# A change to a kernel

A Trainium2 kernel in raw Bass. Each change is traced through the code before it is run; then its result is given, and at the end why.

## The inputs

From the reference program:

~~~python
kernel_name = 'mk_xattn_ffn_d1_seqx_r4_0aba3b'
~~~

The reference program's inputs, by name, type and shape:

~~~text
x: float32 [32, 128, 256]
ctx_1024: float32 [32, 128, 256]
L0_xattn_Wq: float32 [256, 256]
L0_xattn_bq: float32 [256]
L0_xattn_Wk: float32 [256, 256]
L0_xattn_bk: float32 [256]
L0_xattn_Wv: float32 [256, 256]
L0_xattn_bv: float32 [256]
L0_xattn_Wd: float32 [256, 256]
L0_xattn_bd: float32 [256]
L0_ffn_w_red: float32 [256, 16]
L0_ffn_wg: float32 [8, 16]
L0_ffn_W1: float32 [8, 256, 512]
L0_ffn_b1: float32 [8, 512]
L0_ffn_W2: float32 [8, 512, 256]
L0_ffn_b2: float32 [8, 256]
~~~

## The kernel

This version passes the check below. Parts that the changes do not touch are left out, as marked.

~~~python
import concourse.bass as bass
from concourse import mybir
from contextlib import ExitStack
P = 128
C = 256
NH = 16
HD = C // NH
NT = 32
NTOK = NT * P
NE = 8
HID = 512
NG = 16
KC = C // P
KH = HID // P
MIX = 3
NS = NT + NE - 1 - MIX
NSP = NS + 1
NL = NE + 1
EXT = C + NL
NB_ = EXT
RS = EXT + 1
ROW = EXT + 2
RX = ROW
EPS = 1e-5
W1W = KC * HID + KH
NB = P // NH
NC_ = NB // 2
NG_ = NH
W3 = 3 * HD
XR = 14
XC = 4
CR = 5
RB = 6
YR = 4
LAGSB = 4
NH2 = NT // 2
R1 = 20
NH1 = R1 // 2
S1 = (R1 * P - NE * (P - 1)) // P + 1
S2 = NS - S1
S2P = S2 + 1
WHOLE = S2 - MIX
UNITS = WHOLE + 2 * MIX
HALF = P // 2
MIX_AT = NS - 3 - MIX
FAR = 64.0 * P
ROUND = 1.5 * 2.0 ** 23 * P
LAST = NT + 9
FIRST = NT + 2
HOLD = NT - CR
ROUTE = R1 + 7
SLOTS_AT = {t: (t - FIRST,) for t in range(FIRST, LAST + 1)}
NEXT = LAST + 1 - FIRST
MATRIX_AT = (21, 23, 25, 27, 27, 29, 29, 31, 31, 32, 32, 33, 33, 33, 34, 34)
B2_IN = 35
B2_PARTS = 2
STEADY = FIRST + 2
FILLS = {7: 10, 32: 5, 33: 5, 35: 6}
FILLS_ROWS = 8
SECOND_AT = NEXT + 6
INVERSE_IN = (NEXT + 3, NEXT + 4)
ROWS_FIRST = 2
TAKEN_AT = 2
MOMENTS_HELD = FIRST
DOUBLE = 3
TAKEN_BY_SCALAR = (6, 7, 8, 9, 10, 11)
SCORES_AT = NEXT + 1
LATE_UP = {NEXT - 1: (1,), NEXT: (3,), NEXT + 1: (5,), NEXT + 2: (7,), NEXT + 3: (9,), NEXT + 4: (11,)}
LATE_TURNED = {NEXT - 1: (2,), NEXT: (4,), NEXT + 1: (6,), NEXT + 2: (8,), NEXT + 3: (10,), NEXT + 5: (13,)}
BLOCKS_STEADY, BLOCKS_ROUTING, BLOCKS_DRAIN = 3, 4, 2
TURNED_FIRST = (7, *range(NT, STEADY))
OUTPUT_FIRST = range(NT, STEADY)
PAD_FIRST = range(ROUTE + 1, NT)
SELR = NH2 + 2
SCANNED = 3
RV_COUNTS = SCANNED + 2
PIECES = (("gsub", R1), ("rv_a", RV_COUNTS), ("rv_a", RV_COUNTS + 5), ("rv_a", RV_COUNTS + 8), ("rv_a", RV_COUNTS + 12),
          ("selk_a", 1), ("selk_a", 2))
SEMS = ("ld_xx ld_cc ld_x0 ld_x1 ld_x2 ld_c0 ld_c1 st_q0 st_q1 ld_q0 ld_q1 st_r0 st_r1 st_r2 st_r3 st_r4 ld_wq ld_wkv ld_wd ld_wo ld_g ld_gr ld_gt ld_b ld_bd "
        "ld_bc ld_w1 ld_w2 ld_b2 filled ident iotas const cp mask4 pad0 nmax gpow ctr0 ctr gmm gate gx gxs "
        "wqs wTq gsq nr2 wide qq kv kvad qad xb kx pad qk mx lsub exp sm rsm norm tr_a axv axs pvo oT wd x2 nb gm gsub "
        "scaled score st0 va0 va1 ve rs oh cnt rv selr selp selk invmm texp idg ids yo yb "
        "oh_a cnt_a cnt_r rv_a selr_a selp_a selk_a invmm_a texp_a idg_a taken_a "
        "gat0 gat1 gat2 gat3 gat4 gat5 xg sca0 sca1 sca2 sca3 w1s w1a gT gsum rsc up hid htr second gtr gel down").split()
def live(t):
    return 0 <= t < NT
def slotted(s):
    return 0 <= s < NS
def mixed(s):
    return MIX_AT <= s < MIX_AT + MIX
def column(s):
    return s if s < MIX_AT else s + NS - MIX_AT - MIX if mixed(s) else s - MIX
def units(s):
    return [S1 + WHOLE + 2 * (s - MIX_AT) + h for h in range(2)] if mixed(s) else [column(s)]
def build(nc, x, xc, wkvT, wqT, wdT, Wd, bkvq, bd, bd_col, w_redT, wgT_in, wg, W1b, W2, b2, out):
    f32, bf16, i32 = mybir.dt.float32, mybir.dt.bfloat16, mybir.dt.int32
    ALU, ACT, AX = mybir.AluOpType, mybir.ActivationFunctionType, mybir.AxisListType.X
    qkv_scr = nc.dram_tensor("qkv_scr", [NT // 2, P, NH, 2, W3], f32, kind="Internal").ap()
    row_scr = nc.dram_tensor("row_scr", [NTOK, ROW], f32, kind="Internal").ap()
    es = ExitStack()
    with es:
        def sb(name, shape, dt=f32):
            return es.enter_context(nc.sbuf_tensor(name, shape, dt))
        S = {n: es.enter_context(nc.semaphore(n)) for n in SEMS}
        w1b = sb("w1b", [P, NE, W1W])
        b2b = sb("b2b", [P, NE * C])
        w1f = w1b[:, :, :].rearrange("p e n -> p (e n)")
        w2 = sb("w2", [P, NE * KH * C])
        wA = sb("wA", [P, KC * (3 * C + NL)])
# ... lines 110 to 134 left out
        qsum = sb("qsum", [P, KC])
        qkv = [sb(f"qkv{k}", [P, NH, 2, W3]) for k in range(2)]
        ql = [sb(f"ql{k}", [P, NH, 2, W3]) for k in range(2)]
        pad = sb("pad", [P, 3, 4 * C])
        x0 = sb("x0", [P, 2 * NH * P])[:, :]
        kx = x0[:, 0:2 * NG_ * NC_ * HD].rearrange("p (k n) -> p k n", k=2)
# ... lines 141 to 156 left out
        def bank(name):
            return es.enter_context(nc.psum_tensor(name, [P, 512], f32))
# ... lines 159 to 161 left out
        def fl(t):
            return t[:, :, :].rearrange("p a b -> p (a b)")
# ... lines 164 to 179 left out
        ids = sb("ids", [P, NSP], i32)
        texp = sb("texp", [P, S1 + UNITS], i32)
        ohe = oh[:, :, :].rearrange("p n e -> p e n")
        ohe_a = oh[:, 0:R1, :].rearrange("p n e -> p e n")
        def early(o, *shape):
            t = r0[:, o:o + (shape[0] if len(shape) == 1 else shape[0] * shape[1])]
            return t if len(shape) == 1 else t.rearrange("p (a b) -> p a b", b=shape[1])
        def late(o, *shape):
            t = x1[:, o:o + (shape[0] if len(shape) == 1 else shape[0] * shape[1])]
            return t if len(shape) == 1 else t.rearrange("p (a b) -> p a b", b=shape[1])
        selr_a = [r0[:, 768 * k:768 * (k + 1)].bitcast(bf16)[:, 0:P * NH1].rearrange("p (r n) -> p r n", r=P)
                  for k in range(2)]
        selk_a = [r0[:, 1536 + 320 * k:1856 + 320 * k].bitcast(bf16)[:, 0:3 * S1 * NH1]
                  .rearrange("p (w k n) -> p w k n", w=3, k=S1) for k in range(2)]
        key_a, top_a, inc_a, gtm_a = early(2176, R1, NE), early(2368, R1), early(2400, NE, R1), early(2592, NE, R1)
        pre_a = early(2176, NE, R1)
# ... lines 196 to 198 left out
        posr_a, posk_a = (early(3568 + 16 * k, 16).bitcast(bf16)[:, 0:R1] for k in range(2))
        tcmp_a, tsum_a, inv2_a = early(3600, S1, NE), early(3744, S1), early(3768, S1)
        selr = [x0[:, 1152 * k:1152 * (k + 1)].bitcast(bf16).rearrange("p (r n) -> p r n", n=SELR)[:, :, 0:NH2]
                for k in range(2)]
        selk = [x0[:, 2304 + 720 * k:3024 + 720 * k].bitcast(bf16)[:, 0:3 * S2P * NH2]
                .rearrange("p (w k n) -> p w k n", w=3, k=S2P) for k in range(2)]
        key, top, inc = late(0, NT - R1, NE), late(96, NT - R1), late(128, NE, NT)
# ... lines 206 to 209 left out
        exc, slot, lim = late(704, NE, NT), late(960, NE, NT), late(1216, NE, NT)
        pos, rnd = late(1472, NT), late(1504, NT)
        posr, posk = (late(1696 + 16 * k, 16).bitcast(bf16)[:, 0:NT] for k in range(2))
        tcmp, tsum, here = late(1728, UNITS, NE), late(2080, UNITS), late(2304, UNITS, NE)
        inv, emp, inv2 = (late(2112 + 32 * k, S2) for k in range(3))
        gr = [r0[:, k * ROW:(k + 1) * ROW] for k in range(RB)]
        yo = [r0[:, RB * ROW + k * C:RB * ROW + (k + 1) * C] for k in range(YR)]
        w1s = [r1[:, k * W1W:(k + 1) * W1W] for k in range(2)]
        hT = [wA[:, k * HID:(k + 1) * HID].rearrange("p (k c) -> p k c", k=KH) for k in range(2)]
        gT = [wA[:, 2 * HID + k * C:2 * HID + (k + 1) * C].rearrange("p (a c) -> p a c", a=KC) for k in range(2)]
        xg = [r0[:, RB * ROW + (YR + 1 + k) * C:RB * ROW + (YR + 2 + k) * C] for k in range(2)]
        yb = [r0[:, RB * ROW + YR * C:RB * ROW + (YR + 1) * C], r1[:, 2 * W1W:2 * W1W + C]]
        gsum = [sb(f"gsum{k}", [P, 1])[:, :] for k in range(2)]
        rsc = [sb(f"rsc{k}", [P, 1])[:, :] for k in range(2)]
        bH = [bKV, bL]
        second1 = [x0[:, W1W * j:W1W * (j + 1)] for j in range(MIX)]
        first_bias = [x0[:, W1W * MIX + KH * j:W1W * MIX + KH * (j + 1)] for j in range(MIX)]
        second2 = [fl(xt)[:, KH * C * j:KH * C * (j + 1)] for j in range(MIX)]
        def spread(in_):
            return in_.unsqueeze(2).broadcast_to((P, NG_, NC_, HD))
        def quarter(t):
            return t.rearrange("p (g c i) -> p g c i", g=NG_, c=NC_)
        mask_k = mask4[:, :].unsqueeze(1).unsqueeze(3).broadcast_to((P, NG_, NC_, HD))
        def sync_setup(eng):
            eng.dma_start(wT[:, :, 2 * C:3 * C], wqT).then_inc(S["ld_wq"], 16)
            eng.dma_start(wT[:, :, 0:2 * C], wkvT).then_inc(S["ld_wkv"], 16)
            eng.dma_start(bqkv[:, :, :].rearrange("p k c -> p (k c)"), bkvq.broadcast_to((P, 3 * C))
                          ).then_inc(S["ld_b"], 16)
        def sync_setup_output(eng):
            eng.dma_start(wst, Wd.rearrange("(a p) c -> p a c", p=P)).then_inc(S["ld_wo"], 16)
            eng.dma_start(wD[:, :, 0:C], wdT).then_inc(S["ld_wd"], 16)
            eng.dma_start(bdb[:, 0:C], bd.rearrange("(o n) -> o n", o=1).broadcast_to((P, C))).then_inc(S["ld_bd"], 16)
            eng.dma_start(bdm, bd_col).then_inc(S["ld_bc"], 16)
        def expert(eng, m):
            n = m % NE
            if m < NE:
                eng.dma_start(w1b[:, n, :], W1b[n]).then_inc(S["ld_w1"], 16)
            else:
                eng.dma_start(w2[:, n * KH * C:(n + 1) * KH * C], W2[n]).then_inc(S["ld_w2"], 16)
        def sync_x(eng, n):
            if n < NT:
                if n >= XR:
                    eng.wait_ge(S["x2"], n - XR + 2)
                eng.dma_start(xt[:, n % XR:n % XR + 2, 0:C], x[n // 2]).then_inc(S[f"ld_x{n // 2 % 3}"], 16)
        def sync_xc(eng, c):
            if c < NT:
                if c >= XC:
                    eng.wait_ge(S["qq"], c - XC + 2)
                eng.dma_start(xcT[:, c % XC:c % XC + 2, :, :], xc[c // 2]).then_inc(S[f"ld_c{c // 2 % 2}"], 16)
        def sync_inputs(eng):
            eng.wait_ge(S["ld_xx"], 16)
            sync_xc(eng, 2)
            sync_x(eng, 2)
            eng.wait_ge(S["ld_x0"], 16)
            sync_setup_output(eng)
            sync_x(eng, 4)
        def sync_row(eng, g):
            if live(g):
                eng.wait_ge(S["nb"], g + 1)
                eng.wait_ge(S["score"], g + 1)
                eng.dma_start(row_scr[g * P:(g + 1) * P, :], cat[g % CR][:, 0:ROW]).then_inc(S[f"st_r{g % CR}"], 16)
        def sync_matrices(eng, t):
            for m in range(2 * NE):
                if MATRIX_AT[m] == t:
                    expert(eng, m)
        def sync_attention(eng):
            sync_inputs(eng)
            for t in range(LAST + 2):
                p = t // 2
                if live(t) and t % 2 == 1:
                    eng.wait_ge(S["qad"], t + 1)
                    eng.dma_start(qkv_scr[p], qkv[p % 2][:, :, :, :]).then_inc(S[f"st_q{p % 2}"], 16)
                    sync_xc(eng, t + 3)
                    sync_x(eng, t + 5)
                    sync_matrices(eng, t)
                sync_row(eng, t - 10)
                if live(t) and t % 2 == 1:
                    eng.wait_ge(S[f"st_q{p % 2}"], (p // 2 + 1) * 16)
                    if p > 1:
                        eng.wait_ge(S["kx"], t - 3)
                        eng.wait_ge(S["pad"], t - 3)
                    for h in range(2):
                        eng.dma_start(ql[p % 2][64 * h:64 * (h + 1), :, :, :],
                                      qkv_scr[p].rearrange("(h c g) x w d -> h x c g (w d)", h=2, c=NC_)[h]
                                      ).then_inc(S[f"ld_q{p % 2}"], 16)
                if not live(t) or t % 2 == 0:
                    sync_matrices(eng, t)
                m = t - B2_IN
                if 0 <= m < B2_PARTS:
                    if m == 0:
                        eng.wait_ge(S["gxs"], 1)
                    h = NE * C // B2_PARTS
                    eng.dma_start(b2b[:, m * h:(m + 1) * h], b2.rearrange("e c -> (e c)").rearrange("(o n) -> o n", o=1)
                                  [:, m * h:(m + 1) * h].broadcast_to((P, h))).then_inc(S["ld_b2"], 16)
        def pool_setup(eng):
            eng.memset(ident[:, :], 0.0).then_inc(S["filled"], 1)
            eng.memset(mean, -1.0 / C)
            eng.memset(gate[:, :, NE:NL], -C ** -1.5)
            eng.memset(half[:, :], -0.5)
            eng.memset(half2[:, :], -0.5)
            eng.memset(half8[:, :], -0.5)
            eng.memset(va[:, :], 0.0)
            eng.memset(ve[:, :], 1.0).then_inc(S["filled"], 1)
            eng.wait_ge(S["filled"], 1)
            eng.affine_select(out=ident[:, :], in_=ident[:, :], compare_op=ALU.not_equal, fill=1.0,
                              base=0, pattern=[[-1, P]], channel_multiplier=1).then_inc(S["ident"], 1)
            eng.iota(io_r1[:, :], [[1, P]], base=0, channel_multiplier=0, allow_small_or_imprecise_dtypes=True)
            eng.iota(io_k1[:, :], [[P, NSP]], base=0, channel_multiplier=0,
                     allow_small_or_imprecise_dtypes=True).then_inc(S["iotas"], 1)
        def pool_constants(eng):
# ... lines 320 to 341 left out
        def pool_norm(eng):
            eng.wait_ge(S["filled"], 2)
            eng.wait_ge(S["nmax"], 1)
            eng.tensor_tensor(nri[:, :], nrm[:, :], half8[:, :], ALU.pow).then_inc(S["gpow"], 1)
        def pool_context(eng, a):
            if live(a):
                if a == 0:
                    eng.wait_ge(S["ld_cc"], 16)
                else:
                    eng.wait_ge(S[f"ld_c{a // 2 % 2}"], (a // 4 + 1) * 16)
                if a > 1:
                    eng.wait_ge(S["kv"], a - 1)
                for k in range(KC):
                    i_ = eng.tensor_copy(cp[a % 2][:, k, :].rearrange("p (e c h g) -> p e c h g", e=2, c=NC_, h=2),
                                         xcT[:, a % XC, KC + k, :].rearrange("p (h c e g) -> p e c h g", e=2, c=NC_, h=2))
                i_.then_inc(S["cp"], 1)
        def pool_expand(eng, t, z):
# ... lines 359 to 368 left out
            eng.tensor_tensor(quarter(kx[:, z % 2, :]), spread(ql[z // 2 % 2][:, :, z % 2, 0:HD]), mask_k,
                              ALU.mult).then_inc(S["kx"], 1)
        def pool_attention(eng, bound):
            for t in range(-1, LAST + 1):
# ... lines 373 to 409 left out
        def pool_drain(eng, t, z, bound):
            if t == FIRST + 2:
                pool_ffn(eng, t - FIRST, bound)
                eng.wait_ge(S["w1s"], 1)
                pool_expand(eng, t, z)
            else:
                pool_expand(eng, t, z)
                pool_ffn(eng, t - FIRST, bound)
# ... lines 418 to 449 left out
        def pool_end(eng):
            for k in range(YR):
                eng.wait_ge(S[f"sca{k}"], len(range(k, NS, YR)) * 16)
        def vector_setup(eng):
            eng.memset(pad[:, :, :], 0.0).then_inc(S["pad0"], 1)
            eng.wait_ge(S["iotas"], 1)
            for wide, row, n in ((io_r, io_r1, P), (io_k, io_k1, NSP)):
# ... lines 457 to 480 left out
        def shared(s1):
            return s1 + 7 < STEADY
        def blocks(s1):
            if not shared(s1):
                return 0
            t = s1 + 7
            return (BLOCKS_DRAIN if t >= FIRST else BLOCKS_STEADY if t >= NT else
                    BLOCKS_ROUTING if t >= ROUTE or t == 7 else BLOCKS_STEADY)
        def by_vector(s1):
            return sum(1 for s in range(s1 + 1) if blocks(s) < NC_)
        def by_scalar(s1):
            return sum(1 for s in range(s1 + 1) if blocks(s) > 0)
# ... lines 493 to 534 left out
        def vector_kv(eng, a):
            eng.wait_ge(S["kv"], a + 1)
            if a == 0:
                eng.wait_ge(S["ld_b"], 16)
            if a > 3:
                eng.wait_ge(S[f"st_q{a // 2 % 2}"], a // 4 * 16)
            eng.tensor_tensor(record(a)[:, 0:3:2, :, :], bKV[:, :].rearrange("p (w x c) -> p w x c", w=2, c=HD),
                              bqkv[:, 0:2, :].rearrange("p w (x c) -> p w x c", c=HD), ALU.add).then_inc(S["kvad"], 1)
        def vector_q(eng, a):
            eng.wait_ge(S["qq"], a + 1)
            eng.wait_ge(S["rs"], a + 1)
            eng.scalar_tensor_tensor(record(a)[:, 1, :, :], bQ[:, 0:C].rearrange("p (x c) -> p x c", c=HD),
                                     cat[(a - 10) % CR][:, RX:RX + 1],
                                     bqkv[:, 2, :].rearrange("p (x c) -> p x c", c=HD), ALU.mult, ALU.add)
            if a >= XR:
                eng.wait_ge(S["x2"], a - XR + 1)
            eng.tensor_copy(xt[:, a % XR, C:EXT], bQ[:, C:EXT]).then_inc(S["qad"], 1)
# ... lines 552 to 623 left out
        def record(a):
            return qkv[a // 2 % 2][:, :, a % 2, :].rearrange("p x (w c) -> p w x c", c=HD)
        def vector_early(eng, part):
            def after(i_):
                rv_a[0] += 1
                i_.then_inc(S["rv_a"], 1)
                eng.wait_ge(S["rv_a"], rv_a[0])
# ... lines 631 to 663 left out
            if part == 8:
                after(eng.tensor_tensor(tcmp_a, pinc.unsqueeze(1).broadcast_to((P, S1, NE)),
                                        io_k[:, 0:S1, 0:1].broadcast_to((P, S1, NE)), ALU.is_le))
                after(eng.tensor_reduce(tsum_a, tcmp_a, AX, ALU.add))
                eng.tensor_scalar(texp[:, 0:S1], tsum_a, float(NE - 1), None, ALU.min).then_inc(S["texp_a"], 1)
            if part in (5, 6):
                k = part - 5
# ... lines 671 to 688 left out
        def vector_late(eng, part):
            def after(i_):
                rv[0] += 1
                i_.then_inc(S["rv"], 1)
                eng.wait_ge(S["rv"], rv[0])
# ... lines 694 to 746 left out
            if part in (9, 11):
                k = (part - 9) // 2
                n = slice(k * NH2, (k + 1) * NH2)
                eng.tensor_tensor(selr[k], io_r[:, :, :], posr[:, n].unsqueeze(1).broadcast_to((P, P, NH2)),
                                  ALU.is_equal).then_inc(S["selr"], 1)
            if part == 12:
                eng.wait_ge(S["invmm"], 1)
                after(eng.tensor_scalar(inv2, bO[:, 0:S2], -float(P), None, ALU.add))
                after(eng.scalar_tensor_tensor(inv, bO[:, S2P:S2P + S2], float(P), inv2, ALU.mult, ALU.add))
                eng.tensor_scalar(idg[:, S1:NS], inv, 0.0, None, ALU.max).then_inc(S["idg"], 1)
                after(eng.tensor_scalar(emp, bO[:, S2P:S2P + S2], 0.0, float(NTOK + P), ALU.is_equal, ALU.mult))
                eng.tensor_tensor(ids[:, S1:NS], emp, inv, ALU.add).then_inc(S["ids"], 1)
            if part == 13:
                eng.scalar_tensor_tensor(unit, tinc, float(P), delta, ALU.mult, ALU.add)
# ... lines 761 to 768 left out
                after(eng.tensor_reduce(tsum, tcmp, AX, ALU.add))
                eng.tensor_scalar(texp[:, S1:S1 + UNITS], tsum, float(NE - 1), None, ALU.min).then_inc(S["texp"], 1)
        def vector_slot(eng, s):
            vector_weights(eng, s)
            for part in LATE_UP.get(s, ()):
                vector_late(eng, part)
            vector_turned(eng, s)
            vector_hidden(eng, s)
            for part in LATE_TURNED.get(s, ()):
                vector_late(eng, part)
            vector_down(eng, s)
            if s == INVERSE_IN[1]:
                vector_late(eng, 12)
        def vector_weights(eng, s):
            n = s - 1
            if n == 0:
                eng.wait_ge(S["texp_a"], 1)
                eng.wait_ge(S["ld_w1"], 16 * NE)
            if n == S1:
                eng.wait_ge(S["texp"], 1)
            if slotted(n):
                held_v[n] = [eng.value_load(texp[0:1, u:u + 1], min_val=0, max_val=NE - 1) for u in units(n)]
                if mixed(n) or n in TAKEN_BY_SCALAR:
                    return
                ex = held_v[n][0]
                if n > 1:
                    eng.wait_ge(S["gel"], n - 1)
                eng.tensor_scalar(w1s[n % 2], w1f[:, bass.ds(ex * W1W, W1W)], 1.0, None,
                                  ALU.mult).then_inc(S["w1s"], 1)
        def vector_turned(eng, s):
            n = s - 1
            if slotted(n):
                eng.wait_ge(S["gtr"], n + 1)
                if n > 1:
                    eng.wait_ge(S["up"], n - 1)
                eng.tensor_copy(gT[n % 2][:, :, :], bT[:, 0:C].rearrange("p (a c) -> p a c", a=KC)).then_inc(S["gT"], 1)
        def vector_hidden(eng, s):
            a = s - 2
            if mixed(a):
                eng.wait_ge(S["up"], a + 1)
                eng.wait_ge(S["gel"], a - 1)
                eng.tensor_copy(w1s[a % 2][:, 0:HID], bH[a % 2][:, :]).then_inc(S["hid"], 1)
        def down_bank(b):
            return bX if b == NS - 1 else bQ
        def vector_down(eng, s):
            b = s - 3
            if b == 0:
                eng.wait_ge(S["ld_b2"], 16 * B2_PARTS)
            if slotted(b):
                k = b % YR
                eng.tensor_reduce(gsum[b % 2], gr[b % RB][:, C:C + NE], AX, ALU.add).then_inc(S["gsum"], 1)
                eng.wait_ge(S["gsum"], b + 1)
                eng.reciprocal(rsc[b % 2], gsum[b % 2]).then_inc(S["rsc"], 1)
                eng.wait_ge(S["rsc"], b + 1)
                for h, eb in enumerate(held_v[b]):
                    n = slice(HALF * h, HALF * (h + 1)) if mixed(b) else slice(0, P)
                    i_ = eng.scalar_tensor_tensor(yb[b % 2][n, :], b2b[n, bass.ds(eb * C, C)], rsc[b % 2][n, :],
                                                  gr[b % RB][n, 0:C], ALU.mult, ALU.add)
                i_.then_inc(S["yb"], 1)
                eng.wait_ge(S["yb"], b + 1)
                if b >= YR:
                    eng.wait_ge(S[f"sca{k}"], b // YR * 16)
                eng.wait_ge(S["down"], b + 1)
                eng.scalar_tensor_tensor(yo[k], down_bank(b)[:, 0:C], rsc[b % 2], yb[b % 2],
                                         ALU.mult, ALU.add).then_inc(S["yo"], 1)
        def moments(eng, w):
            eng.wait_ge(S["rs"], w + 10)
            eng.activation(junk[:, :], cat[w % CR][:, 0:C], ACT.Square, bias=cat[w % CR][:, EXT - 1:EXT],
                           scale=C ** -0.5, accum_out=va[:, 1:2]).then_inc(S["va1"], 1)
        def scalar_attention(eng):
# ... lines 839 to 849 left out
            for t in range(LAST + 1):
                a, z, s0, s1, w, d = t, t - 5, t - 6, t - 7, t - 8, t - 9
                if live(z) and t in PAD_FIRST:
                    scalar_pad(eng, z)
                if live(s1) and t in TURNED_FIRST:
                    scalar_expand(eng, s1)
                if live(s0):
                    eng.wait_ge(S["lsub"], s0 + 1)
                    if s0 > 0:
                        eng.wait_ge(S["norm"], s0)
                    eng.activation(pr.rearrange("p (m e j c) -> p m c e j", m=KC, e=2, j=NH),
                                   bL[:, 0:C].rearrange("p (m c e j) -> p m c e j", m=KC, c=NC_, e=2),
                                   ACT.Exp, scale=HD ** -0.5).then_inc(S["exp"], 1)
                if live(s1) and shared(s1) and t not in TURNED_FIRST:
                    scalar_expand(eng, s1)
                if live(z) and t not in PAD_FIRST:
                    scalar_pad(eng, z)
                if t == FIRST + 3:
                    for s in SLOTS_AT[FIRST + 2]:
                        scalar_ffn(eng, s)
                for s in SLOTS_AT.get(t, ()):
                    if s >= ROWS_FIRST:
                        scalar_rows(eng, s)
                        scalar_weights(eng, s)
                if t == MOMENTS_HELD + 1:
                    scalar_gate(eng, t - 1)
                if live(s1) and t in OUTPUT_FIRST:
                    scalar_output(eng, s1)
                if t == MOMENTS_HELD + 1:
                    scalar_rows(eng, 1)
                if t != MOMENTS_HELD:
                    scalar_gate(eng, t)
                if live(s1) and t not in OUTPUT_FIRST:
                    scalar_output(eng, s1)
                for s in SLOTS_AT.get(t, ()):
                    if t != FIRST + 2:
                        scalar_ffn(eng, s)
        def scalar_gate(eng, t):
            w, d = t - 8, t - 9
            if live(w):
                eng.wait_ge(S["gm"], w + 1)
                moments(eng, w)
            if live(d):
                scalar_row(eng, t, d)
        def scalar_scores(eng):
            eng.wait_ge(S["scaled"], CR)
            for d in range(HOLD, NT):
                eng.activation(cat[d % CR][:, C:C + NE], gsc[:, d - HOLD, :], ACT.Exp).then_inc(S["score"], 1)
                eng.wait_ge(S["score"], d + 1)
        def scalar_output(eng, s1):
            eng.wait_ge(S["pvo"], s1 + 1)
            if s1 > 0:
                eng.wait_ge(S["wd"], s1)
            eng.activation(oT[:, :, :].rearrange("p m (i b) -> p m i b", i=NH),
                           bO[:, 0:C].rearrange("p (m b i) -> p m i b", m=KC, i=NH),
                           ACT.Copy).then_inc(S["oT"], 1)
        def scalar_pad(eng, z):
            eng.wait_ge(S[f"ld_q{z // 2 % 2}"], (z // 4 + 1) * 32)
            if z > 2:
                eng.wait_ge(S["pvo"], z - 2)
            if z == 0:
                eng.wait_ge(S["pad0"], 1)
            for h in range(2):
                n = slice(64 * h, 64 * (h + 1))
                i_ = eng.activation(pad[n, z % 3, :].rearrange("p (k g h d) -> p k g h d", k=2, g=NG_, h=2)
                                    [:, :, :, h, :], ql[z // 2 % 2][n, :, z % 2, HD:W3]
                                    .rearrange("p g (k d) -> p k g d", k=2), ACT.Copy)
            i_.then_inc(S["pad"], 1)
        def scalar_row(eng, t, d):
            eng.wait_ge(S["rs"], t + 2)
            r = cat[d % CR][:, RS:RS + 1]
            eng.wait_ge(S["gsub"], d + 1)
            if d < HOLD:
                eng.activation(cat[d % CR][:, C:C + NE], glog[:, d, :], ACT.Exp, scale=r).then_inc(S["score"], 1)
            else:
                eng.activation(gsc[:, d - HOLD, :], glog[:, d, :], ACT.Copy, scale=r).then_inc(S["scaled"], 1)
        def scalar_expand(eng, s1):
            eng.wait_ge(S["tr_a"], s1 + 1)
            if blocks(s1) < NC_ and s1 + 7 not in TURNED_FIRST:
                eng.wait_ge(S["axv"], by_vector(s1))
            if s1 > 0:
                eng.wait_ge(S["pvo"], s1)
            else:
                eng.wait_ge(S["mask4"], 1)
            for b in range(blocks(s1)):
                i_ = eng.activation(quarter(ax[:, :])[:, :, b, :], bA[:, 0:C].rearrange("p (g i) -> p g i", g=NG_),
                                    ACT.Copy, scale=mask4[:, b:b + 1])
            i_.then_inc(S["axs"], 1)
        def scalar_rows(eng, s):
            n = s - 1
            if slotted(n):
                k = n % RB
                eng.wait_ge(S[f"gat{k}"], (n // RB + 1) * 16)
                if n > 1:
                    eng.wait_ge(S["gtr"], n - 1)
                eng.activation(xg[n % 2], gr[k][:, 0:C], ACT.Identity, bias=gr[k][:, NB_:NB_ + 1],
                               scale=gr[k][:, RS:RS + 1]).then_inc(S["xg"], 1)
        def scalar_second(eng, s):
            j, half = (s - SECOND_AT) // 2, (s - SECOND_AT) % 2
            if 0 <= j < MIX:
                u = units(MIX_AT + j)
                if j == 0 and half == 0:
                    eng.wait_ge(S["texp"], 1)
                    eng.wait_ge(S["idg"], 1)
                    eng.wait_ge(S["x2"], NT)
                if half == 0:
                    e0 = eng.value_load(texp[0:1, u[0]:u[0] + 1], min_val=0, max_val=NE - 1)
                    eng.activation(first_bias[j], w1f[:, bass.ds(e0 * W1W + KC * HID, KH)], ACT.Copy)
                e1 = eng.value_load(texp[0:1, u[1]:u[1] + 1], min_val=0, max_val=NE - 1)
                if half == 0:
                    eng.activation(second1[j], w1f[:, bass.ds(e1 * W1W, W1W)], ACT.Copy)
                else:
                    eng.activation(second2[j], w2[:, bass.ds(e1 * (KH * C), KH * C)], ACT.Copy).then_inc(S["second"], 1)
        def scalar_weights(eng, s):
            n = s - 1
            if n in TAKEN_BY_SCALAR:
                ex = eng.value_load(texp[0:1, n:n + 1], min_val=0, max_val=NE - 1)
                eng.wait_ge(S["gel"], n - 1)
                eng.activation(w1s[n % 2], w1f[:, bass.ds(ex * W1W, W1W)], ACT.Copy).then_inc(S["w1a"], 1)
        def scalar_ffn(eng, s):
            a = s - 2
            if slotted(a):
                eng.wait_ge(S["up"], a + 1)
                if a > 1:
                    eng.wait_ge(S["down"], a - 1)
                if mixed(a):
                    j = a - MIX_AT
                    eng.wait_ge(S["htr"], j + 1)
                    for k in range(KH):
                        for h, b1 in enumerate((first_bias[j], second1[j][:, KC * HID:W1W])):
                            n = slice(HALF * h, HALF * (h + 1))
                            i_ = eng.activation(hT[a % 2][:, k, n], bA[:, k * P + HALF * h:k * P + HALF * (h + 1)],
                                                ACT.Gelu, bias=b1[:, k:k + 1])
                    i_.then_inc(S["gel"], 1)
                    return
                for k in range(KH):
                    i_ = eng.activation(hT[a % 2][:, k, :], bH[a % 2][:, k * P:(k + 1) * P], ACT.Gelu,
                                        bias=w1s[a % 2][:, KC * HID + k:KC * HID + k + 1])
                i_.then_inc(S["gel"], 1)
        def fill(eng, n, bank_=bX):
            for _ in range(n):
                eng.transpose(bank_[:, 0:P], ident[:, :], ident[:, :])
        def tensor_setup(eng):
            eng.wait_ge(S["ident"], 1)
            fill(eng, 16)
            tensor_means(eng)
            fill(eng, 4, bA)
        def tensor_means(eng):
            eng.wait_ge(S["ld_wq"], 16)
            for k in range(KC):
                i_ = eng.matmul(bX[:, 0:C], mean, wT[:, k, 2 * C:3 * C], start=(k == 0), stop=(k == KC - 1))
            i_.then_inc(S["wqs"], 1)
        def tensor_weights(eng):
            eng.wait_ge(S["ctr"], 1)
            eng.wait_ge(S["ld_gt"], 16)
            for k in range(KC):
                i_ = eng.matmul(bY[:, C + k * NE:C + (k + 1) * NE], wrc[0:NG, k, :], wgT[:, :], start=True, stop=True)
            i_.then_inc(S["gmm"], 1)
        def tensor_kv(eng, a):
            if a > 0:
                eng.wait_ge(S["kvad"], a)
                eng.wait_ge(S[f"ld_c{a // 2 % 2}"], (a // 4 + 1) * 16)
            else:
                eng.wait_ge(S["ld_wkv"], 16)
                eng.wait_ge(S["ld_cc"], 16)
# ... lines 1015 to 1021 left out
        def logits(eng, out_, stat, moving):
            for q in range(2):
                for m in range(KC):
                    for r in range(4):
                        g = 8 * q + 4 * m + r
                        i_ = eng.matmul(out_[32 * r:32 * (r + 1), m * P:(m + 1) * P]
                                        .rearrange("p (c q j) -> p c q j", c=NC_, q=2)[:, :, q, :],
                                        stat[:, 32 * g:32 * (g + 1)], moving[:, g * 64:(g + 1) * 64],
                                        start=True, stop=True)
            return i_
        def values(eng, out_, stat, moving):
            for q in range(2):
                for m in range(KC):
                    for r in range(4):
                        g = 8 * q + 4 * m + r
                        i_ = eng.matmul(out_[32 * r:32 * (r + 1), m * P + q * 64:m * P + (q + 1) * 64],
                                        stat[:, 32 * g:32 * (g + 1)],
                                        moving[:, (8 * m + 2 * r + q) * 64:(8 * m + 2 * r + q + 1) * 64],
                                        start=True, stop=True)
            return i_
        def tensor_attention(eng):
            for t in range(LAST + 1):
# ... lines 1044 to 1046 left out
                if live(s0):
                    eng.wait_ge(S["kx"], s0 + 1)
                    eng.wait_ge(S["pad"], s0 + 1)
                    if s0 > 0:
                        eng.wait_ge(S["exp"], s0)
                    logits(eng, bL, pad[:, s0 % 3, 0:2 * C], kx[:, s0 % 2, :]).then_inc(S["qk"], 1)
                if t == ROUTE + 2:
                    eng.wait_ge(S["cnt_r"], 1)
# ... lines 1055 to 1082 left out
                if live(s1):
                    if s1 > 0:
                        eng.wait_ge(S["oT"], s1)
                    values(eng, bO, pad[:, s1 % 3, 2 * C:4 * C], ax[:, :]).then_inc(S["pvo"], 1)
                slots = SLOTS_AT.get(t, ())
                for s in slots:
# ... lines 1089 to 1115 left out
        def tensor_turn(eng, t, s1):
            eng.wait_ge(S["norm"], s1 + 1)
            if s1 > 0:
                eng.wait_ge(S["axv"], by_vector(s1 - 1))
                eng.wait_ge(S["axs"], by_scalar(s1 - 1))
            for k in range(KC):
                i_ = eng.transpose(bA[:, k * P:(k + 1) * P], a2[s1 % 2][:, k * P:(k + 1) * P], ident[:, :])
            i_.then_inc(S["tr_a"], 1)
        def tensor_gate(eng):
            eng.wait_ge(S["ld_bc"], 16)
            eng.wait_ge(S["ld_wo"], 16)
            for k in range(KC):
                eng.matmul(bY[:, 304:304 + NL], bdm[:, k, :], gate[:, k, :], start=(k == 0), stop=(k == KC - 1))
            for c in range(KC):
                for k in range(KC):
                    i_ = eng.matmul(bY[:, 320 + c * NL:320 + (c + 1) * NL], wst[:, k, c * P:(c + 1) * P], gate[:, k, :],
                                    start=(k == 0), stop=(k == KC - 1))
            i_.then_inc(S["gx"], 1)
        def tensor_counts_a(eng):
            eng.wait_ge(S["oh_a"], 1)
            eng.wait_ge(S["const"], 1)
            eng.matmul(bA[:, C:C + NE * R1], tri[:, :], ohe_a, start=True, stop=True)
            eng.matmul(bY[:, EXT:EXT + NE * R1], ones[:, :], ohe_a, start=True, stop=True).then_inc(S["cnt_a"], 1)
        def tensor_inverse_a(eng):
            eng.wait_ge(S["kvad"], NT)
            for n in range(R1):
                k = n // NH1
                if n % NH1 == 0:
                    eng.wait_ge(S["selk_a"], k + 1)
                i_ = eng.matmul(bKV[:, 0:2 * S1], selr_a[k][:, :, n % NH1],
                                selk_a[k][:, 1:3, :, n % NH1].rearrange("p w k -> p (w k)"),
                                start=(n == 0), stop=(n == R1 - 1))
            i_.then_inc(S["invmm_a"], 1)
        def tensor_counts(eng):
            eng.wait_ge(S["oh"], 1)
            eng.wait_ge(S["x2"], NT)
            eng.wait_ge(S["axv"], by_vector(NT - 1))
            eng.wait_ge(S["axs"], by_scalar(NT - 1))
            eng.matmul(bY[:, 0:NT * NE], tri[:, :], ohe, start=True, stop=True)
            eng.matmul(bA[:, 0:NT * NE], ones[:, :], ohe, start=True, stop=True).then_inc(S["cnt"], 1)
        def tensor_inverse(eng, lo, hi):
            if lo == 0:
                eng.wait_ge(S["oT"], NT)
            for n in range(lo, hi):
                k = n // NH2
                if n % NH2 == 0:
                    eng.wait_ge(S["selk"], k + 1)
                    eng.wait_ge(S["selr"], k + 1)
                i_ = eng.matmul(bO[:, 0:2 * S2P], selr[k][:, :, n % NH2],
                                selk[k][:, 1:3, :, n % NH2].rearrange("p w k -> p (w k)"),
                                start=(n == 0), stop=(n == NT - 1))
            if hi == NT:
                i_.then_inc(S["invmm"], 1)
        def tensor_up(eng, s):
            a = s - 2
            if slotted(a):
# ... lines 1172 to 1175 left out
                if a > 1:
                    eng.wait_ge(S["gel"], a - 1)
                eng.wait_ge(S["gT"], a + 1)
                if mixed(a):
                    j = a - MIX_AT
                    u = units(a)
                    eng.wait_ge(S["second"], j + 1)
                    e0 = held_t[a] = eng.value_load(texp[0:1, u[0]:u[0] + 1], min_val=0, max_val=NE - 1)
                    for c in range(KC):
                        eng.matmul(bH[a % 2][0:HALF, :], gT[a % 2][:, c, 0:HALF],
                                   w1f[:, bass.ds(e0 * W1W + c * HID, HID)], start=(c == 0), stop=(c == KC - 1))
                        i_ = eng.matmul(bH[a % 2][HALF:P, :], gT[a % 2][:, c, HALF:P],
                                        second1[j][:, c * HID:(c + 1) * HID], start=(c == 0), stop=(c == KC - 1))
                    i_.then_inc(S["up"], 1)
                    return
                if a in TAKEN_BY_SCALAR:
                    eng.wait_ge(S["w1a"], sum(1 for n in TAKEN_BY_SCALAR if n <= a))
                else:
                    eng.wait_ge(S["w1s"], sum(1 for n in range(a + 1) if not mixed(n) and n not in TAKEN_BY_SCALAR))
                for k in range(KH):
                    for c in range(KC):
                        i_ = eng.matmul(bH[a % 2][:, k * P:(k + 1) * P],
                                        w1s[a % 2][:, c * HID + k * P:c * HID + (k + 1) * P],
                                        gT[a % 2][:, c, :], start=(c == 0), stop=(c == KC - 1))
                i_.then_inc(S["up"], 1)
        def tensor_rows(eng, s):
            n = s - 1
            if slotted(n):
                eng.wait_ge(S["xg"], n + 1)
                if n > 0:
                    eng.wait_ge(S["gT"], n)
                for k in range(KC):
                    i_ = eng.transpose(bT[:, k * P:(k + 1) * P], xg[n % 2][:, k * P:(k + 1) * P], ident[:, :])
                i_.then_inc(S["gtr"], 1)
        def tensor_hidden(eng, s):
            a = s - 2
            if mixed(a):
                eng.wait_ge(S["hid"], a - MIX_AT + 1)
                eng.wait_ge(S["gel"], a)
                for k in range(KH):
                    i_ = eng.transpose(bA[:, k * P:(k + 1) * P], w1s[a % 2][:, k * P:(k + 1) * P], ident[:, :])
                i_.then_inc(S["htr"], 1)
        def tensor_down(eng, s):
            b = s - 3
            if b == 0:
                eng.wait_ge(S["texp_a"], 1)
                eng.wait_ge(S["ld_w2"], 16 * NE)
            if b == S1:
                eng.wait_ge(S["texp"], 1)
            if slotted(b):
                if mixed(b):
                    eb = held_t[b]
                else:
                    eb = eng.value_load(texp[0:1, column(b):column(b) + 1], min_val=0, max_val=NE - 1)
                if b == 0:
                    eng.wait_ge(S["qad"], NT)
                elif b < NS - 1:
                    eng.wait_ge(S["yo"], b)
                eng.wait_ge(S["gel"], b + 1)
                if mixed(b):
                    for k in range(KH):
                        eng.matmul(bQ[0:HALF, 0:C], hT[b % 2][:, k, 0:HALF],
                                   w2[:, bass.ds(eb * (KH * C) + k * C, C)], start=(k == 0), stop=(k == KH - 1))
                        i_ = eng.matmul(bQ[HALF:P, 0:C], hT[b % 2][:, k, HALF:P],
                                        second2[b - MIX_AT][:, k * C:(k + 1) * C], start=(k == 0), stop=(k == KH - 1))
                    i_.then_inc(S["down"], 1)
                    return
                for k in range(KH):
                    i_ = eng.matmul(down_bank(b)[:, 0:C], hT[b % 2][:, k, :],
                                    w2[:, bass.ds(eb * (KH * C) + k * C, C)],
                                    start=(k == 0), stop=(k == KH - 1))
                i_.then_inc(S["down"], 1)
        rv_a, rv, held_v, held_t = [0], [0], {}, {}
        engines = es.enter_context(nc.Block(no_gpsimd_drain=True))
        @engines.sync
        def _(eng):
            sync_setup(eng)
            sync_attention(eng)
        @engines.gpsimd
        def _(eng):
            pool_setup(eng)
            bound = eng.to_reg(NTOK - 1)
            pool_attention(eng, bound)
            for s in range(NEXT, NS + LAGSB):
                pool_ffn(eng, s, bound)
            pool_end(eng)
        @engines.vector
        def _(eng):
            vector_setup(eng)
            vector_attention(eng)
            for s in range(NEXT, NS + LAGSB):
                vector_slot(eng, s)
        @engines.scalar
        def _(eng):
            scalar_attention(eng)
            for s in range(NEXT, NS + LAGSB):
                if s != SCORES_AT + 1 and not mixed(s - 3):
                    scalar_rows(eng, s)
                scalar_weights(eng, s)
                if mixed(s - 2):
                    scalar_rows(eng, s + 1)
                scalar_ffn(eng, s)
                scalar_second(eng, s)
                if s == SCORES_AT:
                    scalar_rows(eng, s + 1)
                    scalar_scores(eng)
        @engines.tensor
        def _(eng):
            tensor_setup(eng)
            tensor_attention(eng)
            for s in range(NEXT, NS + LAGSB):
                tensor_up(eng, s)
                tensor_rows(eng, s)
                lo = (s - INVERSE_IN[0]) * NH2
                if s in INVERSE_IN:
                    tensor_inverse(eng, lo, lo + NH2 // 2)
                tensor_down(eng, s)
                if s in INVERSE_IN:
                    tensor_inverse(eng, lo + NH2 // 2, lo + NH2)
                tensor_hidden(eng, s)
def laid_out(inputs, np):
    def blocks(w, n):
        return w.reshape(n, P, -1).transpose(1, 0, 2)
    i = {k.replace("L0_xattn_", "").replace("L0_ffn_", ""): np.asarray(v) for k, v in inputs.items()}
    x, ctx = i["x"], i["ctx_1024"]
    def by_channel(w):
        return w.reshape(-1, NH, HD).transpose(0, 2, 1).reshape(-1, C)
    xc = np.stack((x.reshape(NT, P, KC, P), ctx.reshape(NT, P, KC, P)), 2).transpose(0, 4, 2, 3, 1)
    Wd = i["Wd"].reshape(C, 2, KC, 4, HD).transpose(0, 2, 3, 1, 4).reshape(C, C)
    return {
        "x": x.reshape(NT // 2, 2, P, C).transpose(0, 2, 1, 3),
        "xc": xc.reshape(NT // 2, 2, P, 4, P).transpose(0, 2, 1, 3, 4),
# ... lines 1308 to 1322 left out
def kernel(**inputs):
# ... lines 1324 to 1328 left out
    for name, laid in laid_out(inputs, np).items():
        a = np.ascontiguousarray(laid)
        arrays[f"in_{name}"] = a
        args.append(nc.dram_tensor(f"in_{name}", a.shape, mybir.dt.from_np(a.dtype), kind="ExternalInput").ap())
    out = nc.dram_tensor("out", [NTOK, C], mybir.dt.float32, kind="ExternalOutput").ap()
# ... lines 1334 to 1337 left out
~~~

## The check

Each version is built for the chip and then run in the instruction-level simulator with its race detector on. The run must end, and the outputs must be finite and agree with the reference within bounds. A version can fail by a data race, a semaphore race, a deadlock, NaN or inf, wrong values, a read of memory that it has not written, or a refusal by the build. The simulator fills memory that was never written with NaN and refuses most reads of bytes that still belong to an earlier tile.

## Change 1, to the kernel above

~~~diff
--- before.py
+++ after.py
@@ -63,7 +63,8 @@
 TAKEN_AT = 2
 MOMENTS_HELD = FIRST
 DOUBLE = 3
-TAKEN_BY_SCALAR = (6, 7, 8, 9, 10, 11)
+FETCHED = 6
+WR = 4
 SCORES_AT = NEXT + 1
 LATE_UP = {NEXT - 1: (1,), NEXT: (3,), NEXT + 1: (5,), NEXT + 2: (7,), NEXT + 3: (9,), NEXT + 4: (11,)}
 LATE_TURNED = {NEXT - 1: (2,), NEXT: (4,), NEXT + 1: (6,), NEXT + 2: (8,), NEXT + 3: (10,), NEXT + 5: (13,)}
@@ -81,7 +82,7 @@
         "wqs wTq gsq nr2 wide qq kv kvad qad xb kx pad qk mx lsub exp sm rsm norm tr_a axv axs pvo oT wd x2 nb gm gsub "
         "scaled score st0 va0 va1 ve rs oh cnt rv selr selp selk invmm texp idg ids yo yb "
         "oh_a cnt_a cnt_r rv_a selr_a selp_a selk_a invmm_a texp_a idg_a taken_a "
-        "gat0 gat1 gat2 gat3 gat4 gat5 xg sca0 sca1 sca2 sca3 w1s w1a gT gsum rsc up hid htr second gtr gel down").split()
+        "gat0 gat1 gat2 gat3 gat4 gat5 xg sca0 sca1 sca2 sca3 w1s w1d0 w1d1 w1d2 w1d3 gT gsum rsc up hid htr second gtr gel down").split()
 def live(t):
     return 0 <= t < NT
 def slotted(s):
@@ -90,6 +91,8 @@
     return MIX_AT <= s < MIX_AT + MIX
 def column(s):
     return s if s < MIX_AT else s + NS - MIX_AT - MIX if mixed(s) else s - MIX
+def fetched(s):
+    return FETCHED <= s < NS and not mixed(s)
 def units(s):
     return [S1 + WHOLE + 2 * (s - MIX_AT) + h for h in range(2)] if mixed(s) else [column(s)]
 def build(nc, x, xc, wkvT, wqT, wdT, Wd, bkvq, bd, bd_col, w_redT, wgT_in, wg, W1b, W2, b2, out):
@@ -222,6 +225,9 @@
         gsum = [sb(f"gsum{k}", [P, 1])[:, :] for k in range(2)]
         rsc = [sb(f"rsc{k}", [P, 1])[:, :] for k in range(2)]
         bH = [bKV, bL]
+        w1d = [b[:, :, :, :].rearrange("p x t w -> p (x t w)")[:, 0:W1W] for b in (*qkv, *ql)]
+        def first_matrix(a):
+            return w1d[a % WR] if fetched(a) else w1s[a % 2]
         second1 = [x0[:, W1W * j:W1W * (j + 1)] for j in range(MIX)]
         first_bias = [x0[:, W1W * MIX + KH * j:W1W * MIX + KH * (j + 1)] for j in range(MIX)]
         second2 = [fl(xt)[:, KH * C * j:KH * C * (j + 1)] for j in range(MIX)]
@@ -282,6 +288,9 @@
                     sync_xc(eng, t + 3)
                     sync_x(eng, t + 5)
                     sync_matrices(eng, t)
+                if t - 10 == HOLD:
+                    for n in range(FETCHED, FETCHED + WR):
+                        sync_first(eng, n)
                 sync_row(eng, t - 10)
                 if live(t) and t % 2 == 1:
                     eng.wait_ge(S[f"st_q{p % 2}"], (p // 2 + 1) * 16)
@@ -301,6 +310,21 @@
                     h = NE * C // B2_PARTS
                     eng.dma_start(b2b[:, m * h:(m + 1) * h], b2.rearrange("e c -> (e c)").rearrange("(o n) -> o n", o=1)
                                   [:, m * h:(m + 1) * h].broadcast_to((P, h))).then_inc(S["ld_b2"], 16)
+        def sync_first(eng, n):
+            if n == FETCHED:
+                eng.wait_ge(S["texp_a"], 1)
+                eng.wait_ge(S["kx"], NT)
+                eng.wait_ge(S["pad"], NT)
+                for k in range(2):
+                    eng.wait_ge(S[f"st_q{k}"], NH2 // 2 * 16)
+            if n == S1:
+                eng.wait_ge(S["texp"], 1)
+            if fetched(n):
+                if n - WR >= FETCHED:
+                    eng.wait_ge(S["gel"], n - WR + 1)
+                ex = eng.value_load(texp[0:1, column(n):column(n) + 1], min_val=0, max_val=NE - 1)
+                eng.dma_start(w1d[n % WR], W1b.rearrange("e p n -> (e p) n")[bass.ds(ex * P, P), :]
+                              ).then_inc(S[f"w1d{n % WR}"], 16)
         def pool_setup(eng):
             eng.memset(ident[:, :], 0.0).then_inc(S["filled"], 1)
             eng.memset(mean, -1.0 / C)
@@ -788,7 +812,7 @@
                 eng.wait_ge(S["texp"], 1)
             if slotted(n):
                 held_v[n] = [eng.value_load(texp[0:1, u:u + 1], min_val=0, max_val=NE - 1) for u in units(n)]
-                if mixed(n) or n in TAKEN_BY_SCALAR:
+                if mixed(n) or fetched(n):
                     return
                 ex = held_v[n][0]
                 if n > 1:
@@ -870,7 +894,6 @@
                 for s in SLOTS_AT.get(t, ()):
                     if s >= ROWS_FIRST:
                         scalar_rows(eng, s)
-                        scalar_weights(eng, s)
                 if t == MOMENTS_HELD + 1:
                     scalar_gate(eng, t - 1)
                 if live(s1) and t in OUTPUT_FIRST:
@@ -960,12 +983,6 @@
                     eng.activation(second1[j], w1f[:, bass.ds(e1 * W1W, W1W)], ACT.Copy)
                 else:
                     eng.activation(second2[j], w2[:, bass.ds(e1 * (KH * C), KH * C)], ACT.Copy).then_inc(S["second"], 1)
-        def scalar_weights(eng, s):
-            n = s - 1
-            if n in TAKEN_BY_SCALAR:
-                ex = eng.value_load(texp[0:1, n:n + 1], min_val=0, max_val=NE - 1)
-                eng.wait_ge(S["gel"], n - 1)
-                eng.activation(w1s[n % 2], w1f[:, bass.ds(ex * W1W, W1W)], ACT.Copy).then_inc(S["w1a"], 1)
         def scalar_ffn(eng, s):
             a = s - 2
             if slotted(a):
@@ -984,7 +1001,7 @@
                     return
                 for k in range(KH):
                     i_ = eng.activation(hT[a % 2][:, k, :], bH[a % 2][:, k * P:(k + 1) * P], ACT.Gelu,
-                                        bias=w1s[a % 2][:, KC * HID + k:KC * HID + k + 1])
+                                        bias=first_matrix(a)[:, KC * HID + k:KC * HID + k + 1])
                 i_.then_inc(S["gel"], 1)
         def fill(eng, n, bank_=bX):
             for _ in range(n):
@@ -1188,14 +1205,14 @@
                                         second1[j][:, c * HID:(c + 1) * HID], start=(c == 0), stop=(c == KC - 1))
                     i_.then_inc(S["up"], 1)
                     return
-                if a in TAKEN_BY_SCALAR:
-                    eng.wait_ge(S["w1a"], sum(1 for n in TAKEN_BY_SCALAR if n <= a))
+                if fetched(a):
+                    eng.wait_ge(S[f"w1d{a % WR}"], 16 * sum(1 for n in range(a % WR, a + 1, WR) if fetched(n)))
                 else:
-                    eng.wait_ge(S["w1s"], sum(1 for n in range(a + 1) if not mixed(n) and n not in TAKEN_BY_SCALAR))
+                    eng.wait_ge(S["w1s"], a + 1)
                 for k in range(KH):
                     for c in range(KC):
                         i_ = eng.matmul(bH[a % 2][:, k * P:(k + 1) * P],
-                                        w1s[a % 2][:, c * HID + k * P:c * HID + (k + 1) * P],
+                                        first_matrix(a)[:, c * HID + k * P:c * HID + (k + 1) * P],
                                         gT[a % 2][:, c, :], start=(c == 0), stop=(c == KC - 1))
                 i_.then_inc(S["up"], 1)
         def tensor_rows(eng, s):
@@ -1251,6 +1268,8 @@
         def _(eng):
             sync_setup(eng)
             sync_attention(eng)
+            for n in range(FETCHED + WR, NS):
+                sync_first(eng, n)
         @engines.gpsimd
         def _(eng):
             pool_setup(eng)
@@ -1271,7 +1290,6 @@
             for s in range(NEXT, NS + LAGSB):
                 if s != SCORES_AT + 1 and not mixed(s - 3):
                     scalar_rows(eng, s)
-                scalar_weights(eng, s)
                 if mixed(s - 2):
                     scalar_rows(eng, s + 1)
                 scalar_ffn(eng, s)
~~~

### Trace

1. The hunks in diff order.
 - Constants: `TAKEN_BY_SCALAR` goes; `FETCHED = 6` and `WR = 4` come in.
 - `SEMS`: `w1a` goes; `w1d0`..`w1d3` come in.
 - `fetched(s)`: true for 6 <= s < NS and not mixed.
 - `w1d`: four [P, W1W] views over `qkv[0]`, `qkv[1]`, `ql[0]`, `ql[1]`; `first_matrix(a)` picks `w1d[a % 4]` or `w1s[a % 2]`.
 - `sync_attention`: at t - 10 == HOLD, four calls of `sync_first`, before `sync_row`.
 - `sync_first`: waits, a `value_load` of `texp` on the sync engine, and a DMA from `W1b` into `w1d`.
 - `vector_weights`: returns for fetched slots.
 - `scalar_weights`: the function and both calls go.
 - `scalar_ffn` bias, `tensor_up` waits and stationary operand: use `first_matrix`.
 - Sync block: a tail loop over n = FETCHED + WR .. NS - 1.

2. Constants. NS = 32 + 8 - 1 - 3 = 36. S1 = (2560 - 1016) // 128 + 1 = 13. S2 = 23, WHOLE = 20, UNITS = 26, MIX_AT = 30, FIRST = 34, LAST = 41, NEXT = 8, HOLD = 27. W1W = 2*512 + 4 = 1028. Mixed slots are 30, 31, 32; fetched are 6..29 and 33, 34, 35.

3. Shapes. Each `qkv`/`ql` buffer holds 16*2*48 = 1536 floats per partition, and the view takes 1028. The old load `eng.dma_start(w1b[:, n, :], W1b[n])` shows `W1b` as [NE, P, W1W], so "(e p) n" has 1024 rows and `bass.ds(ex * P, P)` ends at most at 7*128 + 128 = 1024. Source and destination are both [128, 1028] f32, with no cast, which suits HWDGE. Bounds hold.

4. Can the sync engine take a value and address DRAM with it? `eng.value_load(texp[0:1, ...])` is used already on vector, scalar and tensor. The sync engine has its own sequencer, and the offset stays on the DRAM side. Nothing printed limits the load to other engines, though no printed line used it on sync before. This stays as a small builder risk.

5. Semaphore number. The list counts roughly 126 names before, with one removed and four added, about 129. The Trainium skill gives 256 per NeuronCore. `w1a` appears in no remaining printed line; `TAKEN_BY_SCALAR` likewise. Omitted parts of `tensor_up` and `scalar_attention` cannot be inspected for them.

6. First fetch, n = 6, at t = 37. Are the old contents dead? `ql` is read by `pool_expand` (`.then_inc(S["kx"], 1)` on the read of `ql[..., 0:HD]`) and by `scalar_pad`, whose second-half copy increments `pad`. The waits `kx >= 32` and `pad >= 32` are the totals for z = 0..31. ScalarE is strict FIFO, so the first-half copy is finished as well. `qkv` is written by `vector_kv` and `vector_q` and read by the store counted in `st_q0`/`st_q1`. Sixteen pairs give eight each, 128, which equals `NH2 // 2 * 16`. The store itself follows `qad >= t + 1`. The reloads into `ql` precede their readers through `ld_q`. All printed users of the four buffers are covered. Omitted allocation lines could hold another view; none is visible.

7. Could those waits block sync in a cycle at t = 37? `kx` 32 is issued by pool at t = 36 (z = 31) in `pool_drain`, after `pool_ffn(2)` and `w1s >= 1`. The first `w1s` comes from slot 0, needing `texp_a` and all `ld_w1`, whose loads leave sync by t = 31 (`MATRIX_AT` m < 8 ends at 31). `pad` 32 is scalar work of t = 36.
 The rows not yet stored are 27..31, one in each of the five `cat` slots, and no row 32 exists to wait for them. Row 26 was issued at t = 36. The `b2` loads (t = 35, 36) are already issued too, so `vector_down(3)` can pass. No printed dependency returns to sync.

8. Why before `sync_row(27)`? That row waits `score >= 28`, which `scalar_scores` supplies at s = 9 after `scalar_ffn(9)`, slot 7. Slots 6 and 7 need their matrices; both were issued before this wait, along with 8 and 9. So the scores arrive, rows 27..31 go out, and the tail loop begins.

9. Tail, first trip: n = 10 waits `gel >= 7`, slot 6's Gelu. Slot 10 is first used by `tensor_up(12)`, and `gel` 7 comes from `scalar_ffn(8)`, long before. n = 11 and 12 wait 8 and 9.
 n = 13 waits `texp`, set by `vector_late(13)` in vector slot 13. Reaching it needs `vector_turned(13)`, `gtr` 13, hence tensor past `tensor_up(13)` on slot 11, whose matrix was issued earlier. `vector_down(12)` needs slot 9. Slot 13's own matrix is needed only at s = 15. No cycle.

10. Ring reuse. For n, the wait is `gel >= n - 3`, meaning slot n - 4 is through Gelu. Its Gelu follows `up`, incremented on the final matmul; the Trainium skill states that matmuls complete in program order and that ScalarE is FIFO. So both matrix and bias reads are done. Middle trip: n = 20 uses w1d0 and waits `gel >= 17`, slot 16. Last trips: 33 uses w1d1 after 29 (`gel >= 30`); 34 uses w1d2, last read by 26, with `gel >= 31`; 35 uses w1d3, last read by 27, with `gel >= 32`. All safe.

11. Tensor counts. a = 6: range(2, 7, 4) gives 2 and 6, one fetched, 16. a = 10: 32. a = 29: range(1, 30, 4) has 9, 13, 17, 21, 25, 29, six, 96. a = 33 adds one, 112. a = 34: 6, 10, .., 26 is six, 30 is mixed, 34 makes seven, 112. These equal the DMAs issued into each buffer.
 Does an increment of two DMAs mix on one semaphore? Each successor waits for a Gelu that follows the tensor's wait for the full previous count, so only one is in flight.

12. `texp` reads. For n <= 12, column n < 13, published by `texp_a`. For 13..29, columns 13..29; 33..35 give columns 30..32, below S1 + WHOLE = 33, all published by `texp`. The final `tensor_scalar` carries each increment.

13. What the removed block leaves. For a <= 5, vector writes `w1s` for n = 0..5 in order, so `w1s >= a + 1` matches exactly. The old waits on `w1a` are replaced in `tensor_up`.
 `w1s` is reused by `vector_hidden` at a = 30..32 with `gel >= a - 1`. At a = 32 this is slot 30's Gelu, which itself waits `htr` 1, so the transposes from `w1s[0]` are done. Earlier users of `w1s` are slots 4 and 5, long finished.

14. Scalar bias read. `first_matrix(a)` on scalar follows `up >= a + 1`, and tensor incremented that only after its `w1d` wait, so the DMA is ordered before the bias read. The address is column 1024 + k of 1028, a [P, 1] pointer.

15. Weighing. The riskiest access is the DMA over `qkv` and `ql`; it is closed by the waits on `kx`, `pad`, `st_q0` and `st_q1` at their totals, and ring reuse is closed by `gel >= n - WR + 1`. Remaining doubts are a register load on the sync engine and unseen views of those buffers. The forecast is that the version passes.

Verdict before the run: it passes the check (chance of passing: 84 in 100).

### Result

The version passed the check. It also gave the right result on a Trainium2 chip.

## Why change 1 passed

A near version deadlocked:

~~~text
DeadlockException: Deadlock detected!
simulate(): machine quiescent with 37 timeline(s) still parked — deadlock:
  Core 0: ACT waits for PE, PE waits for SP, SP waits for ACT.
  Core 0: ACT is stuck at I-4755 (EventSemaphore, just before kernel.py:1000): up (Sem222) is 6 and must be >= 7. PE I-7448 (Matmult, kernel.py:1211) would add 1, but comes 7 instructions after I-7441, where PE is stuck; 29 more instructions would add to it.
  Core 0: PE is stuck at I-7441 (Matmult, kernel.py:1211): w1d2 (Sem217) is 0 and must be >= 16. SP I-357 (DMACopy, kernel.py:323) would add 16, but comes 15 instructions after I-324
~~~

From that version to this one:

~~~diff
--- before.py
+++ after.py
@@ -289,4 +289,7 @@
                     sync_x(eng, t + 5)
                     sync_matrices(eng, t)
+                if t - 10 == HOLD:
+                    for n in range(FETCHED, FETCHED + WR):
+                        sync_first(eng, n)
                 sync_row(eng, t - 10)
                 if live(t) and t % 2 == 1:
@@ -1266,5 +1269,5 @@
             sync_setup(eng)
             sync_attention(eng)
-            for n in range(FETCHED, NS):
+            for n in range(FETCHED + WR, NS):
                 sync_first(eng, n)
         @engines.gpsimd
~~~

The easiest break was the place on the sync queue where the first matrices are requested. `sync_row` for row 27 waits `score` >= 28. Rows 27 to 31 get their scores only from `scalar_scores`, which ScalarE reaches at s = 9, after `scalar_ffn(8)` and `scalar_ffn(9)`, the Gelus of slots 6 and 7. Those need `up` 7 and 8, and TensorE needs the fetched matrices for them.

The passing version calls `sync_first` for n = 6 to 9 under `if t - 10 == HOLD:`, before `sync_row(eng, t - 10)`, and starts the tail at `FETCHED + WR`. The near version fetched everything after `sync_attention`. Its message shows the cycle: ACT waits with `up` at 6 for 7, PE waits with `w1d2` at 0 for 16 (6 % 4 = 2), and SP waits for ACT ahead of that DMA. SP's semaphore is not printed; likely it is `score`, at row 27.

The rule is from the code: a queue issues in order, so a DMA behind a wait cannot feed the work that wait depends on.

The overwritten buffers are kept right by the full totals (`kx` 32, `pad` 32, each `st_q` 128), and ring reuse by `eng.wait_ge(S["gel"], n - WR + 1)`.

The trace in hindsight. The forecast was right. Step 8 decided it: it gave the row 27 wait as the reason for the early fetches, and the near version's deadlock bears that out; steps 6, 7, 9 and 10 close the overwrite, the first waits and the ring. Recounted and agreeing: 129 semaphores, 128 per `st_q`, 96 at slot 29, 112 at slots 33 and 34. The result settles step 4's doubt about a register load on the sync engine, since the build accepted it and the version ran. Steps 5, 6 and 7 touched left-out lines (remaining uses of `w1a`, other views of the four buffers, the order inside the Pool loop); the pass shows no trouble from them in the simulator, and the chip gave the right result.

To carry over. When a load moves onto a queue that also carries waits for late results, check whether any earlier wait on that queue depends, through the other engines, on the data being loaded. Then check that the reused buffers' last readers and stores are waited for at their full counts.
